# A change to a kernel

A Trainium2 kernel in raw Bass. Each change is traced through the code before it is run; then its result is given, and at the end why.

## The inputs

The reference program's inputs, by name, type and shape:

~~~text
x: float32 [32, 32, 512]
ctx_1024: float32 [32, 257, 512]
mask_1x1xSxS2_ik0: int32 [1, 1, 32, 257]
L0_xattn_Wq: float32 [512, 512]
L0_xattn_bq: float32 [512]
L0_xattn_Wk: float32 [512, 512]
L0_xattn_bk: float32 [512]
L0_xattn_Wv: float32 [512, 512]
L0_xattn_bv: float32 [512]
L0_xattn_Wo: float32 [512, 512]
L0_xattn_bo: float32 [512]
L0_attn_Wq: float32 [512, 512]
L0_attn_bq: float32 [512]
L0_attn_Wk: float32 [512, 512]
L0_attn_bk: float32 [512]
L0_attn_Wv: float32 [512, 512]
L0_attn_bv: float32 [512]
L0_ffn_W1: float32 [8, 512, 2048]
L0_ffn_W2: float32 [8, 2048, 512]
L0_ffn_Wg: float32 [512, 8]
L0_ffn_bg: float32 [8]
~~~

## The kernel

This version passes the check below. Parts that the changes do not touch are left out, as marked.

~~~python
from contextlib import ExitStack
from itertools import count
import concourse.bass as bass
from concourse import mybir
F32 = mybir.dt.float32
F16 = mybir.dt.float16
I32 = mybir.dt.int32
U32 = mybir.dt.uint32
ALU = mybir.AluOpType
ACT = mybir.ActivationFunctionType
AX_X = mybir.AxisListType.X
P = 128
B, S, D = 32, 32, 512
L = 257
H = 16
DK = D // H
KC = D // P
HC = P // DK
T = B * S
NT = T // P
PB = 2
STEPS = B // PB
LAST_ROWS = 4 * PB * (D // P)
LM = 256
PAIRS = PB * KC
P_BLOCKS = 2 * KC * LM // P + 1
E, FF = 8, 2048
# ... lines 28 to 32 left out
NF = D // 2
# ... lines 34 to 36 left out
SW = 2.0 ** 12
SK = 2.0 ** 6
SP_ = 2.0 ** 12
# ... lines 40 to 44 left out
ISD = 1.0 / (float(DK) ** 0.5)
def perceiver_block(nc, i, out):
    ctx = ExitStack()
    with ctx:
        def sem(name):
            return ctx.enter_context(nc.semaphore(name))
        KB = 1024
# ... lines 52 to 58 stand in the diff
        FIRST_BANKS = (BG, BH, BA, BB)
        def size(shape, dt):
            n = 2 if dt == F16 else 4
            for x in shape:
# ... lines 63 to 78 left out
            def take(self, shape, dt, parts=P):
                v = view(self.at, shape, dt, parts)
                self.at += -(-size(shape, dt) // 32) * 32
                assert self.at <= self.end, (self.at, self.end)
                return v
        keep = Region(0, 28 * KB)
# ... lines 85 to 89 left out
        mask_bias = keep.take([L], F32)
# ... lines 91 to 95 left out
        rstd = keep.take([NT], F32)
        score_sums = keep.take([PAIRS], F32)
        sums_scaled = keep.take([PAIRS], F32)
        recip = keep.take([PAIRS], F32)
# ... lines 100 to 106 stand in the diff
        perm = keep.take([NT, CAP], F16)
        slot_iota = keep.take([CAP], F32)
        tri16 = keep.take([P], F16)
        ones16 = keep.take([P], F16)
        wg_stage = keep.take([KC, E], F32)
        wg_hl = [keep.take([KC, E], F16) for _ in range(2)]
# ... lines 113 to 118 left out
        logits, is_max, score, slot_of = (keep.take([NT, E], F32) for _ in range(4))
        onehot16 = keep.take([NT, E], F16)
        top, top2 = (keep.take([NT], F32) for _ in range(2))
# ... lines 122 to 126 left out
        ab = [keep.take([2, 2, 4], F16) for _ in range(2)]
        xa = Region(28 * KB, 204 * KB)
        q_off = xa.at
        qT = [xa.take([KC, T], F16) for _ in range(2)]
        wk_off = xa.at
        wk = [xa.take([KC, D], F16) for _ in range(2)]
        wv = [xa.take([KC, D], F16) for _ in range(2)]
        wo_off = xa.at
        wo = [xa.take([KC, D], F16) for _ in range(2)]
        attT = [xa.take([KC, T], F16) for _ in range(2)]
        lnT = attT
        stage_off = xa.at
        ctx_stage = [xa.take([KC, PB * LM], F32) for _ in range(2)]
        ctx_hl = [[xa.take([KC, PB * LM], F16) for _ in range(2)] for _ in range(2)]
        wq = ctx_hl[1]
# ... lines 142 to 148 stand in the diff
        p_rows = [xa.take([P_BLOCKS * P], F16) for _ in range(PB)]
        p_hl = [[z[:, n * KC * LM:(n + 1) * KC * LM].rearrange("p (c x) -> p c x", c=KC) for z in p_rows] for n in range(2)]
        p_last = [z[:, 2 * KC * LM:2 * KC * LM + LAST_ROWS].rearrange("p (r n j) -> p r n j", r=2, n=2) for z in p_rows]
        pt_off = xa.at
        pT = [xa.take([P_BLOCKS, P], F16) for _ in range(PB)]
        p_last_f = xa.take([PAIRS], F32)
        vl_all = xa.take([STEPS, P], F16, parts=LAST_ROWS)
        vl_cur = xa.take([PAIRS, P], F16)
        att_st = [xa.take([KC, PB, S], F16) for _ in range(2)]
        klast = [xa.take([KC, B], F16) for _ in range(2)]
        ctxl_stage = xa.take([KC, B], F32)
        ctxl = [xa.take([KC, B], F16) for _ in range(2)]
        bk_col = xa.take([KC], F32)
        bv_col = xa.take([KC], F32)
        mask_int = view(sm_off, [L], I32)
        q_f = [view(pt_off + n * 2 * KB, [D], F32) for n in range(2)]
        bv_bc = [view(pt_off + 4 * KB + n * KB, [KC, P], F16) for n in range(2)]
        bo_bc = view(pt_off + 6 * KB, [D], F32)
        vlast = [view(sm_off + 2 * KB + n * KB, [D], F16, parts=B) for n in range(2)]
        bias_tile = view(sm_off + 4 * KB, [D], F32)
# ... lines 169 to 175 stand in the diff
        wt_a = [view(a, [2, D], F32) for a in a_at]
        wt_b = [view(a + W_HALF, [2, D], F32) for a in a_at]
        wt_sum = [view(a, [2, D], F32) for a in spare_at]
        wt = [[[view(base + n * W_HALF // 2, [2, D], F16) for n in range(2)] for base in (a_at[k], spare_at[k])]
              for k in range(3)]
        xhat0 = view(wt_off, [NT, D], F32)
# ... lines 182 to 185 left out
        fa = Region(stage_off, 204 * KB)
        dft_off = fa.at
        dft = [fa.take([2, 2, NF], F16) for _ in range(2)]
        idft = fa.take([KC, NF], F32)
        wf_off = fa.at
        wf = [[fa.take([KC, D], F16) for _ in range(2)] for _ in range(3)]
# ... lines 192 to 212 left out
        w_hl = [[view(at + n * PIECE // 2, [PW], F16) for n in range(2)] for at in piece_at]
# ... lines 214 to 219 left out
        hid_hl = [ea.take([FC, CAP], F16) for _ in range(2)]
        hid_f = [ea.take([2, CAP], F32) for _ in range(4)]
# ... lines 222 to 225 left out
        x2_rows = [ea.take([D], F32), ea.take([D], F32, parts=CB)]
        names = """x_landed0 x_landed1 x_landed2 ident_landed consts_landed wq_landed wk_landed wv_landed wo_landed ctxl_landed bias_landed
        ctx_landed0 ctx_landed1 dft_landed idft_landed wt_landed0 wt_landed1 wt_landed2 ab_landed out_landed
# ... lines 229 to 241 stand in the diff
            return lnT[n][:, :, t * P:(t + 1) * P]
        def ln1T_tile(n, t):
            return ln1T[t // HT][n][:, :, t % HT * P:(t % HT + 1) * P]
        def hl_passes(a, b):
            return ((a[0], b[0]), (a[0], b[1]), (a[1], b[0]))
        block = ctx.enter_context(nc.Block())
        @block.sync
        def _(sp):
# ... lines 250 to 258 left out
            for g in range(HC):
                sp.dma_start(mask_int[g * S:(g + 1) * S], i["mask"]).then_inc(s["consts_landed"], 16)
# ... lines 261 to 286 left out
            def p_transposed(m):
                for b in range(PB):
                    sp.wait_ge(s["p_lo"], m * 8 + (4 + 4 * b))
                    sp.wait_ge(s["p_last_ready"], m * 2 + (1 + b))
                    if m > 0:
                        sp.wait_ge(s["pv_ps"], m * 2 - 1 + b)
                    sp.dma_start_transpose(pT[b], p_rows[b]).then_inc(s[f"pt_landed{b}"], 16)
            def load_ctx(st, par):
                sp.wait_ge(s["split_lo"], st - 1)
                sp.dma_start(ctx_stage[par], i["ctx_t"][st]).then_inc(s[f"ctx_landed{par}"], 16)
            load_ctx(2, 0)
            for m in range(STEPS):
# ... lines 299 to 301 left out
                if m + 3 == STEPS:
                    sp.wait_ge(s["split_lo"], STEPS)
# ... lines 304 to 306 left out
            def load_piece(n, e, k):
                src = i["w1"] if k < 4 else i["w2"]
                at = piece_stage(n, k)
                sp.dma_start(e_stage[at], src[bass.ds(e * 4 + k % 4, 1)].rearrange("a p x -> p (a x)")
                             ).then_inc(s[f"e_landed{at}"], 16)
            sp.wait_ge(s["fold_ps"], 3 * KC)
            sp.wait_ge(s["pv_free"], STEPS * PB)
            for k in range(PIECES - 1):
                sp.wait_ge(s["e_lo"], from_zero(k - 3))
# ... lines 316 to 344 left out
        def _(pool):
# ... lines 346 to 354 left out
            g.memset(vl_cur, 0.0).then_inc(s["last_zero"], 1)
            for n in range(KC * 2):
                pool.wait_ge(s["q_f32"], n + 1)
                half, c = divmod(n, KC)
                g.tensor_copy(qT[0][:, c, half * D:(half + 1) * D], q_f[n % 2]).then_inc(s["q_hi"], 1)
# ... lines 360 to 362 left out
            for b in range(PB):
                g.memset(p_rows[b][:, 2 * KC * LM:], 0.0).then_inc(s["last_zero"], 1)
# ... lines 365 to 371 left out
            def last_keys(m, b):
                js = slice(b * KC, b * KC + KC)
                pool.wait_ge(s["recip_done"], m * 2 + (1 + b))
                pool.sem_inc(s["pool_waits"], 1)
                g.tensor_tensor(p_last_f[:, js], sm[:, js, LM], recip[:, js], ALU.mult).then_inc(s["last_f32"], 1)
                pool.wait_ge(s["last_f32"], m * 2 + (1 + b))
                pool.sem_inc(s["pool_waits"], 1)
                both = p_last_f[:, js].unsqueeze(1).broadcast_to((P, 2, KC))
                g.tensor_copy(p_last[b][:, :, 0, js], both).then_inc(s["last_f16"], 1)
                pool.wait_ge(s["last_f16"], m * 2 + (1 + b))
                pool.sem_inc(s["pool_waits"], 1)
                g.tensor_tensor(p_last[b][:, :, 1, js], both, p_last[b][:, :, 0, js], ALU.subtract
# ... lines 384 to 389 stand in the diff
                    g.tensor_tensor(vl_cur[0:LAST_ROWS],
# ... lines 391 to 408 stand in the diff
                    for n in range(2):
                        last = g.tensor_copy(attT[n][:, :, bass.ds(st * (PB * S) - PB * S, PB * S)],
                                             att_st[n].rearrange("p c b q -> p c (b q)"))
                    last.then_inc(s["att_copied"], 1)
                if cur and prev:
                    last_keys(st, 0)
            step(0, prev=False)
            pool.wait_ge(s["bias_done"], 1)
            pool.wait_ge(s["ln_out"], NT)
            g.tensor_tensor(x_tok, x_tok, bias_tile.unsqueeze(1).broadcast_to((P, NT, D)), ALU.add
                            ).then_inc(s["x_biased"], 1)
            last_keys(0, 0)
# ... lines 421 to 442 left out
            def scatter(n, e):
                pool.wait_ge(s["y_out"], n + 1)
                pool.sem_inc(s["pool_waits"], 1)
# ... lines 446 to 455 left out
            def expert(n, e):
                if e + 1 < E:
                    pool.wait_ge(s["xt_ps"], n)
                    pool.sem_inc(s["pool_waits"], 1)
# ... lines 460 to 468 left out
            def round_(r, first=False):
                pool.wait_ge(s["ids_done"], r + 1)
                pool.sem_inc(s["pool_waits"], 1)
# ... lines 472 to 477 left out
                pool.sem_inc(s["pool_waits"], 1)
# ... lines 479 to 485 left out
        def _(act):
            a = nc.scalar
            def hi(dst, src, scale):
                return a.activation(dst, src, ACT.Copy, scale=scale)
            def weight_hi(dst, src, landed):
                act.wait_ge(s[landed], 16)
                hi(dst[0], src, SW).then_inc(s["w_hi"], 1)
# ... lines 493 to 500 left out
            for n in range(KC * 2):
# ... lines 502 to 506 left out
                act.wait_ge(s["q_lo"], from_zero(n - 1))
                c = n % KC
                a.activation(q_f[n % 2], (BC, BD)[n % 2][:], ACT.Identity, bias=bq_scaled[:, c:c + 1],
                             scale=1.0 / SW).then_inc(s["q_f32"], 1)
                if n == 4:
                    act.wait_ge(s["ctxl_landed"], 16)
                    hi(ctxl[0], ctxl_stage, SX).then_inc(s["ctxl_split"], 1)
                    act.wait_ge(s["ab_split"], 1)
                    hi(ab[0], ab_sd, SW).then_inc(s["ab_split"], 1)
# ... lines 516 to 518 left out
                if n == 6:
                    act.wait_ge(s["ctx_landed0"], 16)
                    hi(ctx_hl[0][0], ctx_stage[0], SX).then_inc(s["split_hi"], 1)
            act.wait_ge(s["last_ps"], 1)
            hi(klast[0], BE[:, 0:KC * B].rearrange("p (c b) -> p c b", c=KC), SK / (SX * SW)).then_inc(s["last_hi"], 1)
            act.wait_ge(s["last_ps"], 2)
            hi(vlast[0], BF[0:B, :], 1.0 / SW).then_inc(s["last_hi"], 1)
            def mixing_weights_hi(k, n):
# ... lines 527 to 529 left out
                hi(wt[k][n][0], (wt_sum[k], wt_b[k])[n], SW).then_inc(s["wt_hi"], 1)
            def fold_hi(n):
                act.wait_ge(s["fold_ps"], n + 1)
                hi(wf[n // KC][0][:, n % KC, :], FOLD_BANKS[n % 4][:], SF / (SW * SW)).then_inc(s["fold_hi"], 1)
            def step(st, par, landed, cur=True, prev=True, nxt=True, mixing=None):
                n0 = st * 8
# ... lines 536 to 542 stand in the diff
                        fold_hi(2 * c + 1)
# ... lines 544 to 550 stand in the diff
                    act.wait_ge(s["s_neg"], m * 2 + 1 + b)
                    for j in range(b * KC, b * KC + KC):
                        a.activation(sm[:, j, :], sm[:, j, :], ACT.Exp, bias=neg_max[:, j:j + 1],
                                     scale=ISD / (SX * SK), accum_out=score_sums[:, j:j + 1]
                                     ).then_inc(s["exp_done"], 1)
                def p_hi(m, b):
# ... lines 557 to 575 stand in the diff
                    hi(ctx_hl[1 - par][0], ctx_stage[1 - par], SX).then_inc(s["split_hi"], 1)
                k_hi(2)
                k_hi(3)
                if mixing is not None:
# ... lines 580 to 597 stand in the diff
            with act.Fori(1, STEPS // 2 - 1) as k:
                step(k * 2, 0, k * 16 + 16)
                step(k * 2 + 1, 1, k * 16 + 32)
            step(STEPS - 2, 0, STEPS // 2 * 16, mixing=1)
            step(STEPS - 1, 1, 0, nxt=False, mixing=2)
            step(STEPS, 0, 0, cur=False, nxt=False)
            act.wait_ge(s["abias_ps"], 1)
            hi(dft_bias, BG[:, 0:KC * 4].rearrange("p (c m) -> p c m", c=KC), 1.0 / (SW * SW)).then_inc(s["abias_done"], 1)
            def piece_hi(n, k):
                at = piece_stage(n, k)
                act.wait_ge(s[f"e_landed{at}"], piece_landed(n, k))
                hi(w_hl[k][0], e_stage[at], SG if k < 4 else S2).then_inc(s["e_hi"], 1)
            tokens_hi(ln1T_tile, NT, 0)
            act.wait_ge(s["abias_done"], 1)
            def l2_split(t):
# ... lines 613 to 616 left out
                hi(l2_tile(0, t), l2_f[:, t, :], 1.0).then_inc(s["l2_hi"], 1)
# ... lines 618 to 621 left out
            for n, (m, c, half) in enumerate(SPEC_ORDER):
# ... lines 623 to 629 left out
                if n == 18:
                    act.wait_ge(s["gate_landed"], 16 * 8)
                    hi(wg_hl[0], wg_stage, SG).then_inc(s["wg_split"], 1)
# ... lines 633 to 652 left out
            def expert(n, prev=True, nxt=True):
                for k in range(FC // 2):
                    act.wait_ge(s["h_ps"], n * 8 + k + 1)
                    act.wait_ge(s["h_lo"], from_zero(n * 8 + k - 3))
# ... lines 657 to 659 left out
                    hi(hid_hl[0][:, 2 * k:2 * k + 2, :], hid_f[k % 4], SH).then_inc(s["h_hi"], 1)
# ... lines 661 to 666 left out
                for c in range(KC):
# ... lines 668 to 670 left out
                    hi(yT[:, c, :], (BC, BD)[c % 2][:, 0:CAP], 1.0 / (S2 * SH)).then_inc(s["y_done"], 1)
# ... lines 672 to 686 left out
        def _(dve):
            v = nc.vector
            chain = count(1)
            def lo(dst, src, scale, h):
                return v.scalar_tensor_tensor(dst, src, scale, h, ALU.mult, ALU.subtract)
            def variances(ts, scale=1.0):
# ... lines 693 to 696 left out
                v.tensor_scalar(var_eps[:, ts[0]:ts[-1] + 1], mean_var[:, ts[0]:ts[-1] + 1, 1], EPS, scale, ALU.add,
                                ALU.mult).then_inc(s["ln_var"], 1)
            def normalise(n, dst):
                dve.wait_ge(s["ln_rstd"], n + 1)
                for t in LN_GROUPS[n]:
                    v.tensor_scalar(dst[:, t, :], x_tok[:, t, :], mean_var[:, t, 0:1], rstd[:, t:t + 1],
                                    ALU.subtract, ALU.mult).then_inc(s["ln_out"], 1)
# ... lines 704 to 708 left out
            def weight_lo(n, w, src):
                dve.wait_ge(s["w_hi"], n + 1)
                lo(w[1], src, SW, w[0]).then_inc(s["w_lo"], 1)
# ... lines 712 to 721 left out
            dve.wait_ge(s["consts_landed"], 16 * (6 + HC))
            v.tensor_scalar(bq_scaled, bq_col, SX, None, ALU.mult).then_inc(s["bq_done"], 1)
# ... lines 724 to 728 left out
            v.tensor_scalar(k_bias[0], bk_all, SK, None, ALU.mult).then_inc(s["chain_dve"], 1)
# ... lines 730 to 732 left out
            def query_lo(n):
                half, c = divmod(n, KC)
                cols = slice(half * D, (half + 1) * D)
                dve.wait_ge(s["q_hi"], n + 1)
                v.tensor_tensor(qT[1][:, c, cols], q_f[n % 2], qT[0][:, c, cols], ALU.subtract).then_inc(s["q_lo"], 1)
# ... lines 738 to 743 left out
            v.tensor_scalar(bv_bc[0], bv_all, SW, None, ALU.mult).then_inc(s["chain_dve"], 1)
# ... lines 745 to 752 left out
            lo(ctxl[1], ctxl_stage, SX, ctxl[0]).then_inc(s["ctxl_split"], 1)
            dve.wait_ge(s["ab_split"], 2)
            lo(ab[1], ab_sd, SW, ab[0]).then_inc(s["ab_split"], 1)
# ... lines 756 to 760 left out
            lo(ctx_hl[0][1], ctx_stage[0], SX, ctx_hl[0][0]).then_inc(s["split_lo"], 1)
# ... lines 762 to 766 left out
            lo(vlast[1], BF[0:B, :], 1.0 / SW, vlast[0]).then_inc(s["last_lo"], 1)
            dve.wait_ge(s["bias_landed"], 16)
            dve.wait_ge(s["bias_ps"], 1)
            v.scalar_tensor_tensor(bias_tile, BG[:], 1.0 / (SW * SW), bo_bc, ALU.mult, ALU.add
                                   ).then_inc(s["bias_done"], 1)
            def mixing_weights_lo(k, n):
                dve.wait_ge(s["wt_hi"], 2 * k + n + 1)
                lo(wt[k][n][1], (wt_sum[k], wt_b[k])[n], SW, wt[k][n][0]).then_inc(s["wt_lo"], 1)
            def fold_lo(n):
                dve.wait_ge(s["fold_hi"], n + 1)
                lo(wf[n // KC][1][:, n % KC, :], FOLD_BANKS[n % 4][:], SF / (SW * SW), wf[n // KC][0][:, n % KC, :]
                   ).then_inc(s["fold_free"], 1)
            def step(st, par, cur=True, prev=True, nxt=True, mixing=None):
                n0 = st * 8
# ... lines 781 to 787 stand in the diff
                        fold_lo(2 * c + 1)
# ... lines 789 to 800 stand in the diff
                def maxima(b):
                    js = slice(b * KC, b * KC + KC)
                    dve.wait_ge(s["s_free"], n0 + 4 + 4 * b)
                    v.reduce_max(row_max[:, js], sm[:, js, :], AX_X).then_inc(s["s_max"], 1)
                    dve.wait_ge(s["s_max"], st * 2 + 1 + b)
                    v.tensor_scalar(neg_max[:, js], row_max[:, js], -ISD / (SX * SK), None, ALU.mult
                                    ).then_inc(s["s_neg"], 1)
                def reciprocals(m, b):
                    js = slice(b * KC, b * KC + KC)
                    dve.wait_ge(s["exp_done"], m * 8 + 4 + 4 * b)
                    v.tensor_scalar(sums_scaled[:, js], score_sums[:, js], 1.0 / SP_, None, ALU.mult
                                    ).then_inc(s["sums_sc"], 1)
                    dve.wait_ge(s["sums_sc"], m * 2 + 1 + b)
                    v.reciprocal(recip[:, js], sums_scaled[:, js]).then_inc(s["recip_done"], 1)
                def p_lo(m, b):
                    for j in range(b * KC, b * KC + KC):
                        dve.wait_ge(s["p_hi"], m * 8 + 1 + j)
# ... lines 818 to 833 stand in the diff
                k_lo(1)
                k_lo(2)
                if nxt:
                    dve.wait_ge(s["split_hi"], st + 2)
                    lo(ctx_hl[1 - par][1], ctx_stage[1 - par], SX, ctx_hl[1 - par][0]).then_inc(s["split_lo"], 1)
                k_lo(3)
# ... lines 840 to 849 stand in the diff
                    if prev:
                        dve.wait_ge(s["last_f32"], st * 2)
# ... lines 852 to 875 stand in the diff
                step(k * 2, 0)
                step(k * 2 + 1, 1)
            step(STEPS - 2, 0, mixing=1)
            step(STEPS - 1, 1, nxt=False, mixing=2)
            step(STEPS, 0, cur=False, nxt=False)
            def x1(t):
                dve.wait_ge(s["wo_ps"], t + 1)
                v.scalar_tensor_tensor(x_tok[:, t, :], (BE, BF, BA, BB)[t % 4][:], 1.0 / (SX * SW), x_tok[:, t, :],
                                       ALU.mult, ALU.add).then_inc(s["x1_done"], 1)
# ... lines 885 to 901 left out
            def piece_lo(n, k):
                dve.wait_ge(s["e_hi"], n * 8 + k + 1)
                lo(w_hl[k][1], e_stage[piece_stage(n, k)], SG if k < 4 else S2, w_hl[k][0]).then_inc(s["e_lo"], 1)
            rr, ii, ri, ir = (bind_sums[:, n] for n in range(4))
            a1, a2, b2 = (lhs_bind[:, n] for n in range(3))
            def bind(half, parity):
# ... lines 908 to 912 left out
                v.tensor_tensor(prod, k_, v_, ALU.mult).then_inc(s["products"], 1)
# ... lines 914 to 917 left out
                v.tensor_tensor(prod[:, 1], k_[:, 1], v_[:, 0], ALU.mult).then_inc(s["products"], 1)
# ... lines 919 to 921 left out
                at = (slice(None), parity, bs)
# ... lines 923 to 925 left out
                if parity == 0:
                    last.then_inc(s["chain_dve"], 1)
                    dve.wait_ge(s["chain_dve"], next(chain))
                    at = (slice(0, 1), 0, bs)
# ... lines 930 to 951 left out
            def x2(t):
                bank = (BA, BB, BE, BF)[t % 4]
                even, odd = bank[:, 0:NF], bank[:, NF:D]
# ... lines 955 to 960 left out
                v.tensor_tensor(both[:, 1], both[:, 1], odd, ALU.subtract).then_inc(s["x2_done"], 1)
# ... lines 962 to 982 left out
            lo(wg_hl[1], wg_stage, SG, wg_hl[0]).then_inc(s["wg_split"], 1)
# ... lines 984 to 986 left out
            for n, (t, u) in ((5, LN_GROUPS[5]), (6, LN_GROUPS[6])):
# ... lines 988 to 991 left out
                if n == 5:
                    dve.wait_ge(s["ln_rstd"], n + 1)
                    v.scalar_tensor_tensor(shift[:, t:u + 1], mean_var[:, t:u + 1, 0], -1.0, rstd[:, t:u + 1],
                                           ALU.mult, ALU.mult).then_inc(s["l2_shift"], 1)
# ... lines 996 to 1005 left out
            v.scalar_tensor_tensor(
                logits, BC[:, 0:NT * E].rearrange("p (t e) -> p t e", e=E), 1.0 / (SX * SG), by_tile(bg_bc),
                ALU.mult, ALU.add).then_inc(s["chain_dve"], 1)
# ... lines 1009 to 1013 left out
            v.tensor_tensor(score, is_max, by_tile(rank_order), ALU.mult).then_inc(s["chain_dve"], 1)
# ... lines 1015 to 1019 left out
            v.tensor_tensor(own_ids, onehot16.unsqueeze(3).broadcast_to((P, NT, E, 2)),
                            tok_ids.unsqueeze(2).broadcast_to((P, NT, E, 2)), ALU.mult).then_inc(s["own_done"], 1)
            dve.wait_ge(s["rank_ps"], 1)
            v.scalar_tensor_tensor(slot_of, BD[:, 0:NT * E].rearrange("p (t e) -> p t e", e=E), 1.0, onehot16,
                                   ALU.add, ALU.mult).then_inc(s["chain_dve"], 1)
# ... lines 1025 to 1038 left out
            def gathered(n):
                dve.wait_ge(s["xt_ps"], n)
                for z in range(2):
                    v.tensor_copy(xs[:, z].rearrange("p c x -> p (c x)"),
                                  (BG, BH)[z][:].bitcast(F16)[:, 0:KC * CAP]).then_inc(s["xs_done"], 1)
# ... lines 1044 to 1050 left out
            def rows_out(n):
# ... lines 1052 to 1054 left out
                v.tensor_tensor(y_rows[1], BF[0:CB, :], x2_rows[1], ALU.add).then_inc(s["y_out"], 1)
# ... lines 1056 to 1075 left out
            def round_(r, first):
                if first:
                    slots(slot_of[:, :, 0])
                    dve.wait_ge(s["count_ps"], 1)
                    v.reduce_max(most, BE[:, 0:E], AX_X).then_inc(s["chain_dve"], 1)
# ... lines 1081 to 1110 left out
        def _(pe):
            m = nc.tensor
            def product(out_ap, pairs):
                pairs = list(pairs)
                for n, (w, x) in enumerate(pairs):
                    last = m.matmul(out_ap, w, x, start=(n == 0), stop=(n == len(pairs) - 1))
                return last
            def split_product(out_ap, w, x, wi, xi):
                return product(out_ap, [(u[wi(c)], z[xi(c)]) for c in range(KC) for u, z in hl_passes(w, x)])
            def transpose_tokens(base, src, half):
                for t in range(half * HT, (half + 1) * HT):
                    pe.wait_ge(s["ln_out"], base + t + 1)
                    pe.wait_ge(s["tr_free"], from_zero(base + t - 3))
# ... lines 1124 to 1126 left out
            def queries(ns):
                for n in ns:
                    half, c = divmod(n, KC)
                    pe.wait_ge(s["q_f32"], from_zero(n - 1))
                    split_product((BC, BD)[n % 2][:], wq, lnT,
                                  lambda k: (slice(None), k, slice(c * P, (c + 1) * P)),
                                  lambda k: (slice(None), k, slice(half * D, (half + 1) * D))).then_inc(s["q_ps"], 1)
# ... lines 1134 to 1160 left out
            split_product(BF[0:B, :], ctxl, wv, lambda k: (slice(None), k, slice(None)),
                          lambda k: (slice(None), k, slice(None))).then_inc(s["last_ps"], 1)
            pe.wait_ge(s["w_lo"], 4)
            split_product(BG[:], bv_bc, wo, lambda k: (slice(None), k, slice(None)),
                          lambda k: (slice(None), k, slice(None))).then_inc(s["bias_ps"], 1)
            def fold(n):
                mm, c = divmod(n, KC)
                if n in (0, 2):
                    pe.wait_ge(s["s_free"], STEPS * 8 - (n == 0))
                if n in (1, 3):
                    pe.wait_ge(s["proj_free"], STEPS * 8 - (n == 1))
                pe.wait_ge(s["fold_free"], from_zero(n - 3))
                for parity in range(2):
                    last = product(FOLD_BANKS[n % 4][:, parity * NF:(parity + 1) * NF],
                                   [(u[:, k, c * P:(c + 1) * P], z[:, parity, k, :]) for k in range(2)
                                    for u, z in hl_passes(wt[mm][parity], dft)])
                last.then_inc(s["fold_ps"], 1)
            def step(st, par, cur=True, prev=True):
# ... lines 1179 to 1186 stand in the diff
                        fold(2 * c)
# ... lines 1188 to 1214 stand in the diff
                k_proj(1)
                if not prev:
                    pe.wait_ge(s["last_lo"], 2)
                k_proj(2)
                k_proj(3)
# ... lines 1220 to 1248 stand in the diff
                step(k * 2, 0)
                step(k * 2 + 1, 1)
            step(STEPS - 2, 0)
            step(STEPS - 1, 1)
            pe.wait_ge(s["wt_lo"], 6)
# ... lines 1254 to 1260 stand in the diff
                               [(z[:, parity, k, part * P:(part + 1) * P], u[:, parity, k, :]) for k in range(2)
                                for u, z in hl_passes(ab, dft)])
            last.then_inc(s["abias_ps"], 1)
            pe.wait_ge(s["att_copied"], STEPS)
            for t in range(NT):
                pe.wait_ge(s["x1_done"], from_zero(t - 3))
                if t == 2:
                    pe.wait_ge(s["fold_free"], 3 * KC)
                split_product((BE, BF, BA, BB)[t % 4][:], attT, wo,
                              lambda k: (slice(None), k, slice(t * P, (t + 1) * P)),
                              lambda k: (slice(None), k, slice(None))).then_inc(s["wo_ps"], 1)
# ... lines 1272 to 1277 left out
            def spectra(ns):
                for n in ns:
                    mm, c, half = SPEC_ORDER[n]
                    pe.wait_ge(s["spec_done"], from_zero(n - 1))
                    split_product((BC, BD)[n % 2][:], wf[mm], ln1T[half],
                                  lambda k: (slice(None), k, slice(c * P, (c + 1) * P)),
                                  lambda k: (slice(None), k, slice(None))).then_inc(s["spec_ps"], 1)
            def back(t, parity):
                pe.wait_ge(s["x2_done"], from_zero(t - 3))
# ... lines 1287 to 1290 left out
            def gate_transpose(t):
                pe.wait_ge(s["l2_lo"], t + 1)
                pe.wait_ge(s["lt_done"], from_zero(t - 1))
                bank = (BG, BH)[t % 2][:].bitcast(F16)
# ... lines 1295 to 1339 left out
            product(BE[:, 0:E], [(ones16, onehot16[:, k, :]) for k in range(NT)]).then_inc(s["count_ps"], 1)
# ... lines 1341 to 1354 left out
            def token_transposes(n):
                pe.wait_ge(s["x_rows_landed"], n * 32)
                for part, (lo_, hi_) in enumerate(((0, P), (P, CAP))):
                    for z in range(2):
                        bank = (BG, BH)[z][:].bitcast(F16)
# ... lines 1360 to 1364 left out
            def rows(n):
# ... lines 1366 to 1371 left out
            def expert(n, prev=True, nxt=True, first=False):
                pe.wait_ge(s["xs_done"], n * 2 + 2)
                for k in range(FC // 2):
                    pe.wait_ge(s["e_lo"], n * 8 + k // 2 + 1)
                    pe.wait_ge(s["gelu_done"], from_zero(n * 8 + k - 3))
                    if k == 2:
                        pe.wait_ge(s["y_out"], from_zero(n - 1))
                    for f in range(2):
                        at = (2 * k + f) % 4 * P
# ... lines 1381 to 1387 left out
                for c in range(KC):
                    pe.wait_ge(s["e_lo"], n * 8 + 5 + c)
                    pe.wait_ge(s["y_done"], from_zero(n * 4 + c - 1))
# ... lines 1391 to 1422 left out
def host_constants():
    import numpy as np
    n = np.arange(D)
    f = np.concatenate([np.arange(0, NF, 2), np.arange(1, NF, 2)])
    ang = 2 * np.pi * ((n[:, None] * f[None, :]) % D) / D
    h = NF // 2
    fwd = np.concatenate([np.cos(ang)[:, :h], -np.sin(ang)[:, :h], np.cos(ang)[:, h:], -np.sin(ang)[:, h:]], 1)
    fwd[:, h] = np.where(n % 2, -1.0, 1.0)
# ... lines 1431 to 1433 left out
    fs = fwd[:NF] * SW
    hi = fs.astype(np.float16)
    dft16 = np.stack([hi, (fs - hi).astype(np.float16)])
    def chunks(a):
        return np.ascontiguousarray(a.reshape(KC, P, -1).swapaxes(0, 1))
    return {
        "dft16": np.ascontiguousarray(dft16.reshape(2, 2, P, 2, NF).transpose(0, 2, 3, 1, 4)),
# ... lines 1441 to 1447 stand in the diff
        "rank_order": np.tile(np.arange(E, 0, -1, dtype=np.float32), (P, 1)),
        "tok_ids": np.stack([np.arange(T), np.arange(T) - 2 * T], 1).reshape(NT, P, 2).swapaxes(0, 1).astype(np.float16),
        "id_offset": np.tile(np.array([0, 2 * T], np.float32), (P, 1)),
        "diag": np.tile(np.eye(PAIRS, dtype=np.float32), (LAST_ROWS // PAIRS, 1)),
    }
def lay_out(x, ctx_1024, mask_1x1xSxS2_ik0, L0_xattn_Wq, L0_xattn_bq, L0_xattn_Wk, L0_xattn_bk, L0_xattn_Wv,
            L0_xattn_bv, L0_xattn_Wo, L0_xattn_bo, L0_attn_Wq, L0_attn_bq, L0_attn_Wk, L0_attn_bk, L0_attn_Wv,
            L0_attn_bv, L0_ffn_W1, L0_ffn_W2, L0_ffn_Wg, L0_ffn_bg):
    import numpy as np
    a = np.asarray
    def chunks(w):
        return np.ascontiguousarray(a(w).reshape(KC, P, -1).swapaxes(0, 1))
    def column(b):
        return np.ascontiguousarray(a(b).reshape(KC, P).T)
    c = a(ctx_1024)
    main = c[:, :LM].reshape(STEPS, PB, LM, KC, P).transpose(0, 4, 3, 1, 2).reshape(STEPS, P, KC, PB * LM)
    last = c[:, LM].reshape(B, KC, P).transpose(2, 1, 0)
# ... lines 1465 to 1493 left out
~~~

## The check

Each version is built for the chip and then run in the instruction-level simulator with its race detector on. The run must end, and the outputs must be finite and agree with the reference within bounds. A version can fail by a data race, a semaphore race, a deadlock, NaN or inf, wrong values, a read of memory that it has not written, or a refusal by the build. The simulator fills memory that was never written with NaN and refuses most reads of bytes that still belong to an earlier tile.

## Change 1, to the kernel above

~~~diff
--- before.py
+++ after.py
@@ -52,7 +52,9 @@
         arena = ctx.enter_context(nc.sbuf_tensor("arena", [P, 204 * KB // 4], F32))
         banks = [ctx.enter_context(nc.psum_tensor(f"bank{n}", [P, 512], F32)) for n in range(8)]
         BA, BB, BC, BD, BE, BF, BG, BH = banks
-        proj_banks = (BA, BB, BE, BF)
+        PROJ_BANKS = (BA, BB, BE)
+        SCORE_BANKS = (BC, BD, BF, BH)
+        HALF = P // 2
         TR_BANKS = (BE, BF, BG, BH)
         FOLD_BANKS = (BC, BA, BD, BB)
         H_BANKS = (BA, BB, BE, BF)
@@ -100,7 +102,7 @@
         row_max = keep.take([PAIRS], F32)
         neg_max = keep.take([PAIRS], F32)
         diag = keep.take([PAIRS], F32, parts=LAST_ROWS)
-        own_head = keep.take([HC], F32)
+        own_head = keep.take([2], F32)
         dft_bias = keep.take([KC, 4], F32)
         lhs_bind = keep.take([3, 2, B], F32)
         bind_sums = keep.take([4, 2, B], F32)
@@ -142,7 +144,7 @@
         kT_off = xa.at
         kT = [xa.take([KC, PB, L + 1], F16) for _ in range(2)]
         v_hl = [xa.take([PB * 2, D], F16) for _ in range(2)]
-        q_bd = [xa.take([KC, PB, P], F16) for _ in range(2)]
+        q_bd = [xa.take([KC, PB, HALF], F16) for _ in range(2)]
         sm_off = xa.at
         sm = xa.take([PAIRS, L], F32)
         p_off = xa.at
@@ -169,7 +171,6 @@
         W_HALF = 4 * KB
         wt_off = 204 * KB - 7 * W_HALF
         assert wt_off >= xa.at
-        print('XA', xa.at/1024, wt_off/1024, keep.at/1024, fa.at if 0 else '')
         spare_at = [wt_off, wt_off + 2 * W_HALF, wt_off + 4 * W_HALF]
         a_at = [wt_off + (1 + 2 * n) * W_HALF for n in range(3)]
         wt_stage = [view(a, [KC, D], F32) for a in a_at]
@@ -229,13 +230,16 @@
         vlast_stored vl_landed last_zero last_f32 last_f16 p_last_ready pt_landed0 pt_landed1
         ln_var ln_rstd ln_out tr_ps tr_hi tr_free w_hi w_lo bq_done q_ps q_f32 q_hi q_lo ctxl_split last_ps last_hi last_lo
         bias_ps bias_done x_biased proj_ps proj_hi proj_free split_hi split_lo s_ps s_free s_max s_neg exp_done
-        sums_sc recip_done p_hi p_lo q_ready vl_ready pv_ps pv_hi pv_free att_copied
+        sums_sc recip_done p_hi p_lo q_ready vl_ready pe_waits pv_ps pv_hi pv_free att_copied
         wo_ps x1_done fold_ps fold_hi fold_free wt_sums ab_split abias_ps abias_done wt_hi wt_lo spec_ps spec_done
         products unbound irfft_ps x2_done chain_dve chain_pool pool_waits
         gate_landed l2_shift l2_normal x2_stored l2_stored x_rows_landed own_done xt_ps ids_ps wg_split l2_hi l2_lo lt_ps lt_done logits_ps onehot_done rank_ps count_ps routed
         e_landed0 e_landed1 e_landed2 e_landed3 e_landed4 e_landed5 e_landed6 e_landed7 e_hi e_lo perm_done first_ps xs_done h_ps gelu_done h_hi h_lo
         y_ps y_done yt_ps y_out ids_done rows_landed scattered ranks_moved""".split()
         s = {n: sem(n) for n in names}
+        def proj_bank(n):
+            return PROJ_BANKS[n % 3]
+        pv_rows = BG[:, 0:PAIRS * S].rearrange("p (c b q) -> p c b q", b=PB, c=KC)
         def from_zero(count):
             return max(count, 0) if isinstance(count, int) else count
         def lnT_tile(n, t):
@@ -384,6 +388,19 @@
                                 ).then_inc(s["p_last_ready"], 1)
             def step(st, cur=True, prev=True):
                 if prev:
+                    last_keys(st - 1, 1)
+                if cur:
+                    pool.wait_ge(s["s_ps"], st * PAIRS)
+                    pool.sem_inc(s["pool_waits"], 1)
+                    for n in range(2):
+                        for b in range(PB):
+                            g.tensor_tensor(q_bd[n][:, :, b, :].rearrange("p c (r q) -> p c r q", r=2),
+                                            qT[n][:, :, bass.ds(st * (PB * S) + b * S, S)].unsqueeze(2)
+                                            .broadcast_to((P, KC, 2, S)),
+                                            own_head.unsqueeze(1).unsqueeze(3).broadcast_to((P, KC, 2, S)), ALU.mult)
+                        last = g.tensor_copy(kT[n][:, :, :, LM], klast[n][:, :, bass.ds(st * PB, PB)])
+                    last.then_inc(s["q_ready"], 1)
+                if prev:
                     pool.wait_ge(s["vl_landed"], 64)
                     pool.wait_ge(s["pv_ps"], from_zero(st * 2 - 2))
                     pool.sem_inc(s["pool_waits"], 1)
@@ -391,18 +408,6 @@
                                     vl_all[:, bass.ds(st - 1, 1), :].broadcast_to((LAST_ROWS, PAIRS, P)),
                                     diag.unsqueeze(2).broadcast_to((LAST_ROWS, PAIRS, P)), ALU.mult
                                     ).then_inc(s["vl_ready"], 1)
-                    last_keys(st - 1, 1)
-                if cur:
-                    pool.wait_ge(s["s_ps"], st * PAIRS)
-                    pool.sem_inc(s["pool_waits"], 1)
-                    for n in range(2):
-                        for b in range(PB):
-                            g.tensor_tensor(q_bd[n][:, :, b, :].rearrange("p c (r q) -> p c r q", r=HC),
-                                            qT[n][:, :, bass.ds(st * (PB * S) + b * S, S)].unsqueeze(2)
-                                            .broadcast_to((P, KC, HC, S)),
-                                            own_head.unsqueeze(1).unsqueeze(3).broadcast_to((P, KC, HC, S)), ALU.mult)
-                        last = g.tensor_copy(kT[n][:, :, :, LM], klast[n][:, :, bass.ds(st * PB, PB)])
-                    last.then_inc(s["q_ready"], 1)
                 if prev:
                     pool.wait_ge(s["pv_free"], st * 2)
                     pool.sem_inc(s["pool_waits"], 1)
@@ -536,7 +541,7 @@
                 def k_hi(c):
                     if cur:
                         act.wait_ge(s["proj_ps"], n0 + c + 1)
-                        hi(kT[0][:, c, :, 0:LM], proj_banks[c][:].rearrange("p (b x) -> p b x", b=PB),
+                        hi(kT[0][:, c, :, 0:LM], proj_bank(c)[:].rearrange("p (b x) -> p b x", b=PB),
                            SK / (SX * SW)).then_inc(s["proj_hi"], 1)
                     else:
                         fold_hi(2 * c)
@@ -544,7 +549,7 @@
                 def v_hi(t):
                     if cur:
                         act.wait_ge(s["proj_ps"], n0 + 5 + t)
-                        hi(v_hl[0][:, t, :], proj_banks[t][:], 1.0 / SW).then_inc(s["proj_hi"], 1)
+                        hi(v_hl[0][:, t, :], proj_bank(KC + t)[:], 1.0 / SW).then_inc(s["proj_hi"], 1)
                     else:
                         fold_hi(8 + t)
                 def exp(m, b):
@@ -557,19 +562,12 @@
                     act.wait_ge(s["recip_done"], m * 2 + 1 + b)
                     for j in range(b * KC, b * KC + KC):
                         hi(p_hl[0][b][:, j - b * KC, :], sm[:, j, 0:LM], recip[:, j:j + 1]).then_inc(s["p_hi"], 1)
-                def attention_hi(b):
-                    act.wait_ge(s["pv_ps"], st * 2 - 1 + b)
-                    for r in range(HC):
-                        rows = slice(r * DK, (r + 1) * DK)
-                        last = hi(att_st[0][rows, :, b, :],
-                                  (BG, BH)[b][rows, :].rearrange("p (c x) -> p c x", c=KC)[:, :, r * S:(r + 1) * S],
-                                  1.0 / SP_)
-                    last.then_inc(s["pv_hi"], 1)
-                if prev:
-                    exp(st - 1, 1)
-                k_hi(0)
+                def attention_hi():
+                    act.wait_ge(s["pv_ps"], st * 2)
+                    hi(att_st[0], pv_rows, 1.0 / SP_).then_inc(s["pv_hi"], 1)
                 if prev:
                     p_hi(st - 1, 1)
+                k_hi(0)
                 k_hi(1)
                 if nxt:
                     act.wait_ge(s[f"ctx_landed{1 - par}"], landed)
@@ -580,18 +578,18 @@
                     mixing_weights_hi(mixing, 0)
                 if prev:
                     act.wait_ge(s["att_copied"], from_zero(st - 1))
-                    attention_hi(0)
-                v_hi(0)
-                if prev:
-                    attention_hi(1)
+                    attention_hi()
                 if mixing is not None:
                     mixing_weights_hi(mixing, 1)
+                v_hi(0)
+                if cur:
+                    exp(st, 0)
                 v_hi(1)
                 if cur:
-                    exp(st, 0)
+                    p_hi(st, 0)
                 v_hi(2)
                 if cur:
-                    p_hi(st, 0)
+                    exp(st, 1)
                 v_hi(3)
             step(0, 0, 16, prev=False)
             step(1, 1, 32, mixing=0)
@@ -781,7 +779,7 @@
                 def k_lo(c):
                     if cur:
                         dve.wait_ge(s["proj_hi"], n0 + c + 1)
-                        lo(kT[1][:, c, :, 0:LM], proj_banks[c][:].rearrange("p (b x) -> p b x", b=PB),
+                        lo(kT[1][:, c, :, 0:LM], proj_bank(c)[:].rearrange("p (b x) -> p b x", b=PB),
                            SK / (SX * SW), kT[0][:, c, :, 0:LM]).then_inc(s["proj_free"], 1)
                     else:
                         fold_lo(2 * c)
@@ -789,12 +787,12 @@
                 def v_lo(t):
                     if cur:
                         dve.wait_ge(s["proj_hi"], n0 + 5 + t)
-                        lo(v_hl[1][:, t, :], proj_banks[t][:], 1.0 / SW, v_hl[0][:, t, :]
+                        lo(v_hl[1][:, t, :], proj_bank(KC + t)[:], 1.0 / SW, v_hl[0][:, t, :]
                            ).then_inc(s["proj_free"], 1)
                     else:
                         fold_lo(8 + t)
                 def scores(j):
-                    bank = (BC, BD)[j % 2]
+                    bank = SCORE_BANKS[j % 4]
                     dve.wait_ge(s["s_ps"], n0 + j + 1)
                     v.scalar_tensor_tensor(sm[:, j, :], bank[:, 0:L], bank[:, L:L + 1], mask_bias,
                                            ALU.add, ALU.add).then_inc(s["s_free"], 1)
@@ -818,16 +816,9 @@
                         v.scalar_tensor_tensor(p_hl[1][b][:, j - b * KC, :], sm[:, j, 0:LM], recip[:, j:j + 1],
                                                p_hl[0][b][:, j - b * KC, :], ALU.mult, ALU.subtract
                                                ).then_inc(s["p_lo"], 1)
-                def attention_lo(b):
-                    dve.wait_ge(s["pv_hi"], st * 2 - 1 + b)
-                    for r in range(HC):
-                        rows = slice(r * DK, (r + 1) * DK)
-                        last = lo(att_st[1][rows, :, b, :],
-                                  (BG, BH)[b][rows, :].rearrange("p (c x) -> p c x", c=KC)[:, :, r * S:(r + 1) * S],
-                                  1.0 / SP_, att_st[0][rows, :, b, :])
-                    last.then_inc(s["pv_free"], 1)
-                if prev:
-                    reciprocals(st - 1, 1)
+                def attention_lo():
+                    dve.wait_ge(s["pv_hi"], st)
+                    lo(att_st[1], pv_rows, 1.0 / SP_, att_st[0]).then_inc(s["pv_free"], 2)
                 k_lo(0)
                 if prev:
                     p_lo(st - 1, 1)
@@ -840,10 +831,7 @@
                 if mixing is not None:
                     mixing_weights_lo(mixing, 0)
                 if prev:
-                    attention_lo(0)
-                v_lo(0)
-                if prev:
-                    attention_lo(1)
+                    attention_lo()
                 if mixing is not None:
                     mixing_weights_lo(mixing, 1)
                 if cur:
@@ -852,24 +840,22 @@
                     else:
                         dve.wait_ge(s["x_biased"], 1)
                         dve.wait_ge(s["vlast_stored"], 32)
-                    scores(0)
-                    scores(1)
+                    for j in range(KC):
+                        scores(j)
+                    maxima(0)
+                v_lo(0)
+                if cur:
+                    reciprocals(st, 0)
                 v_lo(1)
                 if cur:
-                    scores(2)
-                    scores(3)
-                    maxima(0)
-                    scores(4)
-                    scores(5)
-                    reciprocals(st, 0)
+                    for j in range(KC, PAIRS):
+                        scores(j)
+                    maxima(1)
                 v_lo(2)
                 if cur:
-                    scores(6)
-                    scores(7)
-                    maxima(1)
+                    p_lo(st, 0)
+                    reciprocals(st, 1)
                 v_lo(3)
-                if cur:
-                    p_lo(st, 0)
             step(0, 0, prev=False)
             step(1, 1, mixing=0)
             with dve.Fori(1, STEPS // 2 - 1) as k:
@@ -1179,8 +1165,8 @@
                 n0 = st * 8
                 def k_proj(c):
                     if cur:
-                        pe.wait_ge(s["proj_free"], from_zero(n0 + c - 3))
-                        split_product(proj_banks[c][:], wk, ctx_hl[par],
+                        pe.wait_ge(s["proj_free"], from_zero(n0 + (-1, 0, -2, 1)[c]))
+                        split_product(proj_bank(c)[:], wk, ctx_hl[par],
                                       lambda k: (slice(None), k, slice(c * P, (c + 1) * P)),
                                       lambda k: (slice(None), k, slice(None))).then_inc(s["proj_ps"], 1)
                     else:
@@ -1188,27 +1174,36 @@
                         fold(2 * c + 1)
                 def v_proj(t):
                     if cur:
-                        pe.wait_ge(s["proj_free"], n0 + 1 + t)
-                        split_product(proj_banks[t][:], ctx_hl[par], wv,
+                        pe.wait_ge(s["proj_free"], n0 + 2 + t)
+                        split_product(proj_bank(KC + t)[:], ctx_hl[par], wv,
                                       lambda k: (slice(None), k, slice(t * P, (t + 1) * P)),
                                       lambda k: (slice(None), k, slice(None))).then_inc(s["proj_ps"], 1)
                     else:
                         fold(8 + t)
                 def attention(b):
                     for c in range(KC):
-                        cols = slice(c * P, (c + 1) * P)
-                        j = b * KC + c
-                        pairs = [(v_hl[u][:, b * 2 + kt, cols], pT[b][:, (z * KC + c) * 2 + kt, :])
+                        pairs = [(v_hl[u][:, b * 2 + kt, c * P:(c + 1) * P], pT[b][:, (z * KC + c) * 2 + kt, :])
                                  for kt in range(2) for u, z in ((0, 0), (0, 1), (1, 0))]
-                        pairs.append((vl_cur[:, j, :], pT[b][:, P_BLOCKS - 1, :]))
-                        last = product((BG, BH)[b][:, cols], pairs)
+                        pairs.append((vl_cur[:, b * KC + c, :], pT[b][:, P_BLOCKS - 1, :]))
+                        cols = slice((c * PB + b) * S, (c * PB + b + 1) * S)
+                        for n, (w, x) in enumerate(pairs):
+                            for r in range(HC):
+                                own = slice(r * DK, (r + 1) * DK)
+                                at = (r + 2 * (c % 2)) % HC
+                                last = m.matmul(BG[own, cols], w[:, own], x[:, at * S:(at + 1) * S],
+                                                start=(n == 0), stop=(n == len(pairs) - 1))
                     last.then_inc(s["pv_ps"], 1)
-                def scores(j):
-                    b, c = divmod(j, KC)
-                    pe.wait_ge(s["s_free"], from_zero(n0 + j - 1))
-                    product((BC, BD)[j % 2][:, 0:L + 1],
-                            [(u[:, c, b, :], z[:, c, b, :]) for u, z in hl_passes(q_bd, kT)]
-                            ).then_inc(s["s_ps"], 1)
+                def scores(b):
+                    for c in range(0, KC, 2):
+                        pe.wait_ge(s["s_free"], from_zero(n0 + b * KC + c - 2))
+                        pe.sem_inc(s["pe_waits"], 1)
+                        tiles = [(c + odd, r, (r + odd) % 2) for odd in range(2) for r in range(2)]
+                        for n, (u, z) in enumerate(hl_passes(q_bd, kT)):
+                            for cc, r, at in tiles:
+                                rows = slice(r * HALF, (r + 1) * HALF)
+                                last = m.matmul(SCORE_BANKS[cc][at * HALF:(at + 1) * HALF, 0:L + 1], u[rows, cc, b, :],
+                                                z[rows, cc, b, :], start=(n == 0), stop=(n == 2))
+                        last.then_inc(s["s_ps"], 2)
                 if cur:
                     pe.wait_ge(s["split_lo"], st + 1)
                 k_proj(0)
@@ -1220,29 +1215,19 @@
                 if prev:
                     pe.wait_ge(s["vl_ready"], st)
                     pe.wait_ge(s["pv_free"], from_zero(st * 2 - 2))
-                    pe.wait_ge(s["pt_landed0"], st * 16)
-                    attention(0)
-                v_proj(0)
-                if prev:
-                    pe.wait_ge(s["pt_landed1"], st * 16)
-                    attention(1)
+                    for b in range(PB):
+                        pe.wait_ge(s[f"pt_landed{b}"], st * 16)
+                        attention(b)
                 if cur:
                     pe.wait_ge(s["q_ready"], st + 1)
                     pe.wait_ge(s["proj_free"], n0 + 4)
                     scores(0)
-                    scores(1)
+                v_proj(0)
                 v_proj(1)
                 if cur:
-                    scores(2)
-                    scores(3)
+                    scores(1)
                 v_proj(2)
-                if cur:
-                    scores(4)
-                    scores(5)
                 v_proj(3)
-                if cur:
-                    scores(6)
-                    scores(7)
             step(0, 0, prev=False)
             step(1, 1)
             with pe.Fori(1, STEPS // 2 - 1) as k:
@@ -1254,7 +1239,7 @@
             pe.wait_ge(s["dft_landed"], 32)
             step(STEPS, 0, cur=False)
             pe.wait_ge(s["ab_split"], 3)
-            pe.wait_ge(s["pv_free"], STEPS * PB - 1)
+            pe.wait_ge(s["pv_free"], STEPS * PB)
             for c in range(KC):
                 parity, part = divmod(c, 2)
                 last = product(BG[:, c * 4:(c + 1) * 4],
@@ -1441,7 +1426,7 @@
         "idft": chunks(inv[:, :NF].astype(np.float32)),
         "ident": np.eye(P, dtype=np.float32),
         "ident16": np.eye(P, dtype=np.float16),
-        "own_head": np.repeat(np.eye(HC, dtype=np.float32), DK, 0),
+        "own_head": np.tile(np.repeat(np.eye(2, dtype=np.float32), DK, 0), (2, 1)),
         "slot_iota": np.tile(np.arange(1, CAP + 1, dtype=np.float32), (P, 1)),
         "tri16": np.triu(np.ones((P, P), np.float16), 1),
         "ones16": np.ones((P, P), np.float16),
~~~

### Trace

1. The hunks, in order.
- Banks: `PROJ_BANKS` has three banks (BA, BB, BE), `SCORE_BANKS` four (BC, BD, BF, BH), `HALF` is 64.
- `own_head` is `[2]`; `q_bd` is `[KC, PB, 64]`; a print goes.
- `pe_waits`, `proj_bank(n)` and `pv_rows` (BG columns 0:256) are new.
- Pool: `last_keys(st-1, 1)`, then `q_bd`/`kT` column LM, then `vl_cur`.
- ACT: bank indices, one `attention_hi`, `exp(st, 1)` moved into its own step.
- DVE: bank indices, one `attention_lo` adding 2 to `pv_free`, a new order for scores, reciprocals and `p_lo`.
- PE: new `proj_free` thresholds, attention per head, scores in 64-row tiles, a new order.
- The abias wait becomes `STEPS * PB`; the host's `own_head` is retiled.

2. Projection banks. Products n=0..7 use BA BB BE BA BB BE BA BB, and the next step restarts at BA. `(-1, 0, -2, 1)[c]`: c=0 needs BA's product 6 freed, a count of n0-1. c=1 needs BB's product 7, n0. c=2 needs BE's product 5, n0-2. c=3 needs this step's product 0, n0+1. For v, product 4+t follows product t+1, a count of n0+2+t, as written. At step 0 `from_zero` gives 0,0,0,1. `k_lo` and `v_lo` still run in product order, so the counts name the right products.

3. Score banks. Does a pair overwrite an unread bank? For b=0, c=0 the wait is n0-2: BC and BD held j=4,5 of the previous step, freed at n0-2. For c=2 it is n0, covering j=6,7. For b=1 it is n0+2 and n0+4, covering j=0,1 and j=2,3. Each pair adds 2 to `s_ps`; DVE waits n0+j+1, so j=0 passes at n0+2, when both banks are complete. The `last` matmul of a pair covers the others, since the Trainium skill (TensorE) states that matmuls complete in program order.

4. Row tiles. For c even, rows 0-63 write partitions 0-63 and rows 64-127 write partitions 64-127. For c odd the halves are exchanged in another bank. Do two row tiles collide? The Trainium skill (PSUM) quotes a vendor rule that different row tiles must not access one bank at once, while its measurements place the collision in one bank × quadrant. Here each bank × quadrant has a single row tile for all three passes, and different quadrants are disjoint. `start=(n == 0)` clears only the quadrants written, so the second tile does not clear the first. By the measured rule this is clean; the vendor's wording by bank leaves a residual risk.

5. Head order. `own_head` on the host is 64×2 tiled to 128×2, so partitions 0-31 and 64-95 select r=0, the others r=1. For even c, head h lands at rows 32h; for odd c, at 32((h+2)%4). Attention reads `at = (r + 2 * (c % 2)) % HC`: c=1, head 0 reads block 2, which matches. The mask is loaded once per 32-row group from the same source, so exchanging heads leaves it right. `bank[:, L:L+1]` is moved with the same rows.

6. Attention in BG. Out partitions `r*32`, M=32, K=128: column tile r, legal starts. Columns `(c*PB+b)*32` agree with `p (c b q)` in `pv_rows`, and end at 256. Does a later group's start destroy an earlier one? In a quadrant, one (b,c) group ends all seven passes before the next starts; a start clears bits and leaves data. Heads interleave only across quadrants. ACT waits `pv_ps >= st*2`, both batches, before reading.

7. Attention counters. `pv_hi` is 1 per step and DVE waits `st`. `pv_free` reaches 2st; PE waits 2st-2, pool waits 2st, SP's expert load waits 32. The abias product in BG waits 32 too. SP waits `pv_ps >= 2m-1+b`, which attention(b) of step m produces. ACT's `att_copied >= st-1` protects `att_st`, and DVE inherits it by `pv_hi`.

8. Buffers under the moved exp and reciprocals. At step st, scores write `sm` after `last_f32 >= 2st`, both pool reads of step st-1, and after `p_lo(st-1, 1)`, which waited for ACT's `p_hi`. `recip` and `score_sums` for b=1 have the same protection; `exp_done` was waited before `neg_max` is rewritten. `p_rows[0]` is rewritten by `p_hi(st, 0)` after `attention_hi`, whose `pv_ps` followed both `pt_landed` counts. `p_hl[1]` on DVE and `p_last` on pool follow `pv_hi` and `recip_done`. `p_rows[1]` is rewritten a step later. No open read is found.

9. Pool's order. `q_bd` is rewritten after `s_ps >= 8st`, all of the previous scores. `vl_cur` waits `pv_ps >= 2st-2`. PE needs `vl_ready` before attention and `q_ready` before scores; pool gives both with no wait on this step's attention. Step 16 skips the `cur` part. This closes.

10. Deadlock, by hand at middle step 5 (n0=40). ACT does `p_hi(4, 1)` from a reciprocal already issued in step 4. `k_lo(0)`, `p_lo(4, 1)` follow, SP transposes, PE attends. PE scores(0) needs `proj_free` 44, from `k_lo(3)`. DVE does `attention_lo`, j=0..3, maxima; PE v0, v1 need 42, 43. ACT v_hi(0), exp 0; DVE v_lo(0), reciprocals 0. PE scores(1) needs `s_free` 42 and 44, issued before DVE's `v_lo(0)`. DVE then takes v_lo(1), j=4..7; ACT p_hi 0, v_hi(2), exp 1; DVE v_lo(2), p_lo 0, reciprocals 1. PE v3 needs 45, from `v_lo(0)`. No cycle. At step 0 DVE also awaits `x_biased`; pool reaches it after `step(0)`, with `bias_done` given before DVE's step 0.

11. First and last use of the banks. BF held `vlast`; PE waits `last_lo >= 2` before `k_proj(2)`, hence before scores. BH held early transposes; scores wait `q_ready`, behind queries that read the transposed tokens (the transposes' own waits are partly left out). BG's bias product is read before `bias_done`, which pool passes before `vl_ready` 1. Fold: BC needs j=4 of step 15, count 125, the wait is 127; BD has 128; BA needs 127, which is waited; BB 128. Output products in BE and BF follow those waits.

12. Space and new operands. Two `q_bd` halves shrink by 1 KiB each, so later offsets move down 2 KiB and keep 32-byte alignment; the overlays at `sm_off` and `pt_off` move with their regions. `own_head` is padded to 32 bytes both before and after. 258 score columns fit in one bank. `pe_waits` is never waited on. The loaded shape of `own_head` is in left-out lines.

13. Weighing. No thresholds, layouts or orders were found wrong. The riskiest access is the pair of row tiles in one score bank; `at * HALF` keeps them in disjoint quadrants, and `s_free` orders reuse. A bank-wide conflict rule would make it B. The forecast is a pass.

Verdict before the run: it passes the check (chance of passing: 77 in 100).

### Result

The version passed the check. It also gave the right result on a Trainium2 chip.

## Why change 1 passed

A near version failed with a data race:

~~~text
PsumBankConflict: PSUM bank conflict (core 0): Activation READ(bank6) and the earlier PE WRITE(bank6) both use PSUM bank 6, partitions 0-31, and nothing orders them: the earlier instruction is PE instruction #549 and engine Activation is only synchronized with PE instructions through #504.
Prior Instruction I-4392 :  PE Matmult out=[dt.float32@bank6_set+160:[[512, 32], [1, 32]]] in=[dt.float16@arena_set+80752:[[104448, 128], [1, 32]], dt.float16@arena_set+65184:[[104448, 128], [1, 32]]] start_tensor_calc=False stop_tensor_calc=False tile_size=(128, 32) tile_position=(0, 0) 
[cut]
~~~

From that version to this one (the hunks that bear on the fault; 2 others are left out):

~~~diff
--- before.py
+++ after.py
@@ -564,7 +563,7 @@
                     for j in range(b * KC, b * KC + KC):
                         hi(p_hl[0][b][:, j - b * KC, :], sm[:, j, 0:LM], recip[:, j:j + 1]).then_inc(s["p_hi"], 1)
-                def attention_hi(b):
-                    act.wait_ge(s["pv_ps"], st * 2 - 1 + b)
-                    hi(att_st[0][:, :, b, :], own_rows(BG, b), 1.0 / SP_).then_inc(s["pv_hi"], 1)
+                def attention_hi():
+                    act.wait_ge(s["pv_ps"], st * 2)
+                    hi(att_st[0], pv_rows, 1.0 / SP_).then_inc(s["pv_hi"], 1)
                 if prev:
                     p_hi(st - 1, 1)
@@ -580,6 +579,5 @@
                 if prev:
                     act.wait_ge(s["att_copied"], from_zero(st - 1))
-                    attention_hi(0)
-                    attention_hi(1)
+                    attention_hi()
                 if mixing is not None:
                     mixing_weights_hi(mixing, 1)
@@ -819,7 +817,7 @@
                                                p_hl[0][b][:, j - b * KC, :], ALU.mult, ALU.subtract
                                                ).then_inc(s["p_lo"], 1)
-                def attention_lo(b):
-                    dve.wait_ge(s["pv_hi"], st * 2 - 1 + b)
-                    lo(att_st[1][:, :, b, :], own_rows(BG, b), 1.0 / SP_, att_st[0][:, :, b, :]).then_inc(s["pv_free"], 1)
+                def attention_lo():
+                    dve.wait_ge(s["pv_hi"], st)
+                    lo(att_st[1], pv_rows, 1.0 / SP_, att_st[0]).then_inc(s["pv_free"], 2)
                 k_lo(0)
                 if prev:
@@ -834,6 +832,5 @@
                     mixing_weights_lo(mixing, 0)
                 if prev:
-                    attention_lo(0)
-                    attention_lo(1)
+                    attention_lo()
                 if mixing is not None:
                     mixing_weights_lo(mixing, 1)
~~~

The easiest place to break is BG. Both batches' outputs now sit in that one bank on all 128 partitions, where the starting kernel gave batch 0 BG and batch 1 BH, so reading one while PE wrote the other was safe. Here `act.wait_ge(s["pv_ps"], st * 2)` holds ACT until both batches' last products are done. DVE follows through `pv_hi`, and PE's next attention waits `pv_free` at `from_zero(st * 2 - 2)`.

The near version read batch 0 in BG at `st * 2 - 1 + b`, while PE could still be in batch 1. The message names bank6, which is BG, and its write at +160 is column block 5. The near layout is not printed, but the operand addresses fall in `pT[1]` (block 11, columns 64-95) and in row 3 of `v_hl[0]` at column 128, which gives b=1, c=1. Instruction #549 lies 45 past #504. If #504 is batch 0's last product, 28 for c=0 and 16 more reach n=4, r=0, matching tile (0, 0) and both stop and start False. That numbering is likely, not printed. Disjoint columns do not help: the Trainium skill on PSUM makes bank × quadrant the unit of a collision, and the message applies bank and partitions. Joining the reads removes it.

Score tiles share a bank but hold different quadrants, `at * HALF`.

The trace in hindsight. The forecast was right. Step 6 decided it, with "both batches, before reading", and step 7 closed the return path through `pv_free`. The counts recompute: `proj_free` n0-1, n0, n0-2, n0+1 for the keys; `s_free` 42 and 44 at step 5; folds 127 and 128. Step 4 left open whether two row tiles in one bank conflict bank-wide; the checker's pass shows it does not apply such a rule here, and the right result on the chip fits the measured quadrant rule. Steps 11 and 12 leaned on left-out lines, for the transposes' waits and the loaded shape of `own_head`.

To carry over. When outputs that had separate PSUM banks are packed into one, check that each reader waits for the last write to every shared bank × quadrant, not only for its own columns, or that the writes it does not wait for wait for that reader.
